# A change to a kernel

A Trainium2 kernel in raw Bass. Each change is traced through the code before it is run; then its result is given, and at the end why.

## The inputs

From the reference program:

~~~python
kernel_name = 'mk_decoder_postln_d1_seqx_r4_22a964'
~~~

The reference program's inputs, by name, type and shape:

~~~text
x: float32 [32, 256, 256]
ctx_1024: float32 [32, 120, 256]
L0_attn_latent_w: float32 [256, 72]
L0_attn_latent_b: float32 [72]
L0_attn_Wd_w: float32 [16, 256, 72]
L0_attn_Wd_b: float32 [16, 72]
L0_attn_out_w: float32 [1152, 256]
L0_attn_out_b: float32 [256]
L0_xattn_Wq: float32 [256, 16, 64]
L0_xattn_Wk: float32 [256, 16, 64]
L0_xattn_Wv: float32 [256, 16, 64]
L0_xattn_Wo: float32 [16, 64, 256]
L0_ffn_gate_w: float32 [16, 256]
L0_ffn_Wg: float32 [16, 512, 256]
L0_ffn_Wu: float32 [16, 512, 256]
L0_ffn_Wd: float32 [16, 256, 512]
L0_ffn_Ws_g: float32 [512, 256]
L0_ffn_Ws_u: float32 [512, 256]
L0_ffn_Ws_d: float32 [256, 512]
~~~

## The kernel

This version passes the check below. Parts that the changes do not touch are left out, as marked.

~~~python
from collections import namedtuple
from contextlib import ExitStack
import numpy as np
import concourse.bass as bass
from concourse import mybir
F32 = mybir.dt.float32
F32R = mybir.dt.float32r
U32 = mybir.dt.uint32
ALU = mybir.AluOpType
ACT = mybir.ActivationFunctionType
AXIS = mybir.AxisListType
P = 128
B, T, C = 32, 256, 256
# ... lines 14 to 47 left out
def upto(J, g, per=1, more=0):
    return J * (BODY * per) + (per * (g + 1) + more)
def upto_seq(J, b, per=1, more=0):
    return J * (SEQS * per) + (per * (b + 1) + more)
def upto_pair(J, pr, per=1, more=0):
    return J * (SEQS // 2 * per) + (per * (pr + 1) + more)
def upto_two(J, b, per=1, more=0):
# ... lines 55 to 63 left out
def over_bodies(eng, body, first, end, after, begin=0):
    for J in range(begin, first):
# ... lines 66 to 69 left out
    for J in range(end, after):
        body(J)
def three(pe, out, stat_hi, stat_lo, mov_hi, mov_lo, start, stop):
    pe.matmul(out, stat_hi, mov_hi, start=start, stop=False, skip_group_check=True)
    pe.matmul(out, stat_hi, mov_lo, start=False, stop=False, skip_group_check=True)
    return pe.matmul(out, stat_lo, mov_hi, start=False, stop=stop, skip_group_check=True)
def two(pe, out, stat_hi, stat_lo, mov_hi, mov_lo, start, stop):
    pe.matmul(out, stat_hi, mov_hi, start=start, stop=False, skip_group_check=True)
    rows = slice(0, AT + REST)
    return pe.matmul(out, stat_lo[rows], mov_lo[rows], start=False, stop=stop, skip_group_check=True)
Engines = namedtuple("Engines", "sync gpsimd tensor scalar vector")
class Alloc:
# ... lines 82 to 85 left out
    def sb(self, name, shape, dt=F32):
        return self.ctx.enter_context(self.nc.sbuf_tensor(f"{self.tag}_{name}", shape, dt))
    def split(self, name, shape):
        return self.sb(name + "_hi", shape, F32R), self.sb(name + "_lo", shape, F32R)
    def sem(self, name):
        self.sems.append(self.nc.alloc_semaphore(name=f"{self.tag}_{name}"))
# ... lines 92 to 95 left out
def f32(ap):
    return ap.bitcast(F32)
# ... lines 98 to 105 left out
def upto_slot(J, g, per=1, more=0):
    return J * (SA_BODY * per) + (per * (g + 1) + more)
def upto_group(J, c, per=1, more=0):
    return J * (SA_GROUPS * per) + (per * (c + 1) + more)
def upto_row(J, c, i, per=1, more=0):
    return J * (2 * SA_GROUPS * per) + (per * (2 * c + i + 1) + more)
def upto_tile(J, t, per=1, more=0):
# ... lines 113 to 125 left out
def moves(piece):
    _, first, end, _ = piece
# ... lines 128 to 134 left out
class CrossAhead:
    def __init__(self, al, first):
# ... lines 137 to 141 left out
        with ExitStack() as lent:
            self.w = {n: tuple(lent.enter_context(al.nc.sbuf_tensor(f"cross_{n}_{part}", self.shapes[n], F32R)) for part in ("hi", "lo"))
# ... lines 144 to 152 left out
        return [part[:].rearrange("p k n -> p (k n)") for part in self.w[CROSS[n]]]
def self_attention(nc, al, bank, ident, cross, d):
    x_hi, x_lo = al.split("xT", [P, 2, KC, 2, T])
    q_tile = al.sb("q_tile", [P, 2, 2, 2, T], F32R)
    q = al.sb("q", [P, RING, 2, 2, 2, T], F32R)
    kvT = al.sb("kvT", [P, 2, T])
    kvT_a, kvT_b = al.sb("kvT_a", [P, 2, 2, T], F32R), al.sb("kvT_b", [P, 2, 2, T], F32R)
    wd_hi, wd_lo = al.split("wd", [P, KC, H * L])
    lw_hi, lw_lo = al.split("lw", [P, KC, P])
    xT_raw = al.sb("xT_raw", [P, KC, 2, T])
    ow = al.sb("ow", [P, 2, H * C], F32R)
    qbias, lbias, hbias = al.sb("qbias", [P, QT]), al.sb("lbias", [P, 1]), al.sb("hbias", [P, DIRECT])
    minus_low = al.sb("minus_low", [P, 1])
    mask = al.sb("mask", [P, 3, P])
    kv_hi, kv_lo = al.split("kv", [P, 2, 2, TT, P])
    shift = al.sb("shift", [P, RING, 4])
    total = al.sb("total", [P, RING, 4])
    inverse = al.sb("inverse", [P, RING, 4])
    with ExitStack() as first:
        first.enter_context(nc.sbuf_tensor("sa_between", [P, (RING + 4) * 2 * 3 * P - 2 * KC * DIRECT * P], F32))
        wh_hi, wh_lo = (first.enter_context(nc.sbuf_tensor(f"sa_wh_{n}", [P, KC, DIRECT * P], F32R)) for n in ("hi", "lo"))
        wd_raw = first.enter_context(nc.sbuf_tensor("sa_wd_raw", [P, KC, H * L], F32))
        lw_raw = first.enter_context(nc.sbuf_tensor("sa_lw_raw", [P, KC, P], F32))
        wh_raw = first.enter_context(nc.sbuf_tensor("sa_wh_raw", [P, KC, DIRECT * P], F32))
        used = KC * (H * L + P + DIRECT * P)
        first.enter_context(nc.sbuf_tensor("sa_below", [P, 4 * RING * T + 2 * TT * C - used], F32))
        ow_raw = first.enter_context(nc.sbuf_tensor("sa_ow_raw", [P, OW_RING, 2, 2 * C], F32))
    prob = al.sb("prob", [P, RING, 2, 3 * P])
    pT_hi, pT_lo = al.split("pT", [P, 2, 2, 3 * P])
    y_hi, y_lo = al.split("y", [P, RING, 2, T])
    x_res = al.sb("x_res", [P, 2, TT, C])
    res = al.sb("res", [P, 2, TT, C])
    x1 = al.sb("x1", [P, 2, TT, C])
    al.sb("behind", [P, 2 * H * C - 4 * RING * T - 3 * 2 * TT * C])
    obias, half = al.sb("obias", [P, C]), al.sb("half", [P, TT])
    stats, meanvar = al.sb("stats", [P, 2, TT, 6]), al.sb("meanvar", [P, 2, TT, 2])
    var_eps, rstd = al.sb("var_eps", [P, 2, TT]), al.sb("rstd", [P, 2, TT])
    Q, SC, TR, PV, O = bank[0], bank[1:3], bank[3:5], bank[5], bank[6:8]
    HEAD = Q, O[1], *TR, O[0], PV
    def first_body(J):
        return isinstance(J, int) and J == 0
    def heads_at(J, m):
        n = HEAD_SLOT.index(m) if first_body(J) and m in HEAD_SLOT else None
        return [(h, h // 2, h % 2) for h in (2 * n, 2 * n + 1)] if n is not None else []
    def skipped(J, t, h):
        return first_body(J) and t < QT and h < DIRECT
    def kv_bank(J, c):
        return PV if isinstance(J, int) and SA_GROUPS * J + c == 0 else Q
    lw_in, bias_in, w_hi, w_lo, const = al.sem("lw_in"), al.sem("bias_in"), al.sem("w_hi"), al.sem("w_lo"), al.sem("const")
    wd_in = [al.sem(f"wd_in{n}") for n in range(WD_PARTS)]
    owhi_done, ow_done, obias_in = al.sem("owhi_done"), al.sem("ow_done"), al.sem("obias_in")
    ow_in = [al.sem(f"ow_in{n}") for n in range(OW_RING)]
    xT_in = al.sem("xT_in")
    res_in = [al.sem(f"res_in{i}") for i in range(2)]
    x1_out, o_mm, o_read = cross.x1_out, cross.o_mm, cross.o_read
    q_in = [al.sem(f"q_in{i}") for i in range(2)]
    wh_in, head_mm, head_hi, head_lo, head_dup = (
        [al.sem(f"wh_in{n}") for n in range(DIRECT // 2)], al.sem("head_mm"), al.sem("head_hi"), al.sem("head_lo"), al.sem("head_dup"))
    xhi_done, xlo_done, xres_done = al.sem("xhi_done"), al.sem("xlo_done"), al.sem("xres_done")
    kvT_mm, kvT_done, kvTa_done, kvTb_done = al.sem("kvT_mm"), al.sem("kvT_done"), al.sem("kvTa_done"), al.sem("kvTb_done")
    kv_tr, kvhi_done, kv_done = al.sem("kv_tr"), al.sem("kvhi_done"), al.sem("kv_done")
    ydup_done = al.sem("ydup_done")
    q_mm, qhi_done, qlo_done = al.sem("q_mm"), al.sem("qhi_done"), al.sem("qlo_done")
    s_mm, s_read, exp_done = al.sem("s_mm"), al.sem("s_read"), al.sem("exp_done")
    inv_done, p_done = al.sem("inv_done"), al.sem("p_done")
    p_tr, pThi_done, pTlo_done = al.sem("p_tr"), al.sem("pThi_done"), al.sem("pTlo_done")
    pv_mm, yhi_done, ylo_done = al.sem("pv_mm"), al.sem("yhi_done"), al.sem("ylo_done")
    st_done, mv_done, ve_done, rstd_done, x1_done = (
        al.sem("st_done"), al.sem("mv_done"), al.sem("ve_done"), al.sem("rstd_done"), al.sem("x1_done"))
    spare_dve, spare_pool, spare_sp = cross.spare["dve"], cross.spare["pool"], cross.spare["sp"]
    def wd_part(n):
        return slice(n * H * L // WD_PARTS, (n + 1) * H * L // WD_PARTS)
    def wh_part(n):
        return slice(n * 2 * P, (n + 1) * 2 * P)
    KV_MM, KV_TR = 0, 1
    Q_SLOT, Q_SLOT_FIRST = (2, 3, 5, 6, 8, 9, 11, 12, 14), (None, None, None, 6, 8, 10, 12, 13, 14)
# ... lines 229 to 236 stand in the diff
    READ, STATS, RSTD, X1 = (LAST + OL + 1, LAST + OL + 2), (GROUP + 14, 2 * GROUP + 2), (GROUP + 15, 2 * GROUP + 3), (2 * GROUP + 2, 2 * GROUP + 5)
    CROSS_SPLIT = (6, 7, 8)
    OW_LOAD, OW_HI, WO_LOAD = {3: 6, 4: 13, 5: 15, 6: 17, 7: 19}, (None, 10, 12, 14, 16, 18, 20, 22), 2 * GROUP - 4
    def tile_at(J, m):
        slots = Q_SLOT_FIRST if isinstance(J, int) and J == 0 and m < GROUP else Q_SLOT
        return m // GROUP * QT + slots.index(m % GROUP) if m % GROUP in slots else None
    def ow_pair(p):
        return ow[:, :, 2 * p * C:2 * (p + 1) * C], ow_raw[:, p % OW_RING]
    def due(J, m, at):
        return [((m - at[i]) // GROUP, i) for i in range(2) if (m - at[i]) % GROUP == 0 and group_exists(J, (m - at[i]) // GROUP)]
    def sync(sp):
        def load_wd(n):
            sp.dma_start(wd_raw[:, :, wd_part(n)], d["wd"].rearrange("(k p) n -> p k n", p=P)[:, :, wd_part(n)]).then_inc(wd_in[n], 16)
        def load_xT(J, c):
            for i in range(2):
                sp.dma_start(xT_raw[:, :, i], d["xT"][J * (2 * SA_GROUPS) + (2 * c + i)].rearrange("(k p) t -> p k t", p=P)).then_inc(xT_in, 16)
        def load_ow(p):
            for a, name in enumerate(("ow_a", "ow_b")):
                sp.dma_start(ow_raw[:, p % OW_RING, a], d[name][:, 2 * p * C:2 * (p + 1) * C]).then_inc(ow_in[p % OW_RING], 16)
        def load_wh(n):
            sp.dma_start(wh_raw[:, :, wh_part(n)], d["wh"].rearrange("(k p) n -> p k n", p=P)[:, :, wh_part(n)]).then_inc(wh_in[n], 16)
        load_xT(0, 0)
        sp.dma_start(lw_raw[:], d["lw"].rearrange("(k p) n -> p k n", p=P)).then_inc(lw_in, 16)
        load_wh(0)
        for to, name in ((lbias, "lbias"), (hbias, "hbias"), (qbias, "qbias")):
            sp.dma_start(to[:], d[name]).then_inc(bias_in, 16)
        sp.sem_inc(q_in[0], 16 * (TILE_MOVES[0] + TILE_MOVES[2]))
        sp.sem_inc(q_in[1], 16 * (TILE_MOVES[1] + sum(moves(piece) for piece in pieces(3) if piece[0] < DIRECT)))
        load_wh(1)
        load_ow(0)
        load_wd(1)
        load_wh(2)
        load_wd(2)
        load_wd(3)
        load_wd(0)
        load_ow(1)
        load_ow(2)
        sp.dma_start(obias[:], d["obias"]).then_inc(obias_in, 16)
        sp.wait_ge(const, 8)
        def load_cross():
            for i in range(2):
                sp.wait_ge(x1_out[i], 16)
                sp.dma_start(cross.x_raw[:, i], d["x1"][i].rearrange("(t p) c -> p t c", p=P)).then_inc(cross.x_in[i], 16)
                sp.dma_start(cross.cT_raw[:, :, i], d["ctxT"][i].rearrange("(k p) s -> p k s", p=P)).then_inc(cross.c_in, 16)
            sp.wait_ge(q_mm, QT * GROUPS)
            for n in range(len(CROSS) - 1):
                sp.dma_start(cross.raw[n].rearrange("p (k n) -> p k n", k=KC),
                             d[CROSS[n]].rearrange("(k p) n -> p k n", p=P)).then_inc(cross.w_in[n], 16)
        def slot(J, m):
            if isinstance(J, int) and J == SA_BODIES and m == 0:
                load_cross()
            c, u = m // GROUP, m % GROUP
            t = tile_at(J, m)
            if t is not None and group_exists(J, c):
                j = t % QT
                need_alone(sp, qlo_done, upto_tile(J, t), spare_sp)
                need(sp, s_mm, upto_slot(J, c * GROUP + 2 * (pieces(j)[-1][0] // 2 - RING) + 1, 2))
                for h, lo, end, row in pieces(j):
                    if skipped(J, t, h):
                        continue
                    n, r, hh = end - lo, h // 2 % RING, h % 2
                    landed = q_in[t % 2]
                    sp.dma_start(f32(q[lo:end, r, hh]), f32(q_tile[row:row + n, t % 2])).then_inc(landed, 16)
                    if end > REST:
                        at = max(lo, REST)
                        sp.dma_start(f32(q[L + at - REST:L + end - REST, r, hh, 0]),
                                     f32(q_tile[row + at - lo:row + n, t % 2, 0])).then_inc(landed, 16)
                    if lo < REST:
                        to = min(end, REST)
                        sp.dma_start(f32(q[AT + lo:AT + to, r, hh, 1]), f32(q_tile[row:row + to - lo, t % 2, 0])).then_inc(landed, 16)
            if u == X_NEXT and group_exists(J, c + 1):
                need(sp, xlo_done, upto_row(J, c, 1))
                load_xT(J, c + 1)
            if first_body(J):
                for p, at in OW_LOAD.items():
                    if m == at:
                        sp.wait_ge(ow_done, p - OW_RING + 1)
                        load_ow(p)
            if isinstance(J, int) and J == 0 and m == WO_LOAD:
                sp.dma_start(cross.raw[-1], d["wo"]).then_inc(cross.w_in[-1], 16)
            for c, i in due(J, m, RES_IN):
                need(sp, o_read, upto_row(J, c, i - 2))
                sp.dma_start(x_res[:, i], d["x"][J * (2 * SA_GROUPS) + (2 * c + i)].rearrange("(t p) c -> p t c", p=P)).then_inc(res_in[i], 16)
            for c, i in due(J, m, X1):
                need(sp, x1_done, upto_row(J, c, i, TT))
# ... lines 322 to 331 stand in the diff
        pool.affine_select(out=minus_low[:], in_=minus_low[:], compare_op=ALU.is_ge, fill=0.0, base=-L,
                           pattern=[[0, 1]], channel_multiplier=1).then_inc(const, 1)
        pool.affine_select(out=mask[:, 0], in_=mask[:, 0], compare_op=ALU.is_ge, fill=MASKED, base=0,
                           pattern=[[-1, P]], channel_multiplier=1).then_inc(const, 1)
        pool.affine_select(out=mask[:, 2], in_=mask[:, 2], compare_op=ALU.is_ge, fill=MASKED, base=0,
                           pattern=[[-1, P]], channel_multiplier=1).then_inc(const, 1)
        pool.wait_ge(const, 8)
        def split_x(J, c, i):
            need(pool, xhi_done, upto_row(J, c, i))
            pool.tensor_tensor(x_lo[:, c % 2, :, i], xT_raw[:, :, i], f32(x_hi[:, c % 2, :, i]), ALU.subtract).then_inc(xlo_done, 1)
        def slot(J, m):
            for h, r, hh in heads_at(J, m):
                pool.wait_ge(head_hi, h + 1)
                pool.tensor_scalar(q[AT:AT + REST, r, hh, 1], f32(q[0:REST, r, hh, 0]), 1.0, 1.0, ALU.mult, ALU.mult).then_inc(head_dup, 1)
                pool.wait_ge(head_dup, h + 1)
            g = m - IL
            if slot_exists(J, g):
                r = g % RING
                need_alone(pool, inv_done, upto_slot(J, g), spare_pool)
                for hh in range(2):
                    pool.tensor_scalar(prob[:, r, hh, 0:P], prob[:, r, hh, 0:P], inverse[:, r, 2 * hh:2 * hh + 1],
                                       1.0, ALU.mult, ALU.mult)
                    pool.tensor_scalar(prob[:, r, hh, P:3 * P], prob[:, r, hh, P:3 * P],
                                       inverse[:, r, 2 * hh + 1:2 * hh + 2], 1.0, ALU.mult, ALU.mult).then_inc(p_done, 1)
            g = m - PL
            if slot_exists(J, g):
                r = g % RING
                need(pool, p_done, at_most(upto_slot(J, m - IL, 2), 2 * B * NP))
                need_alone(pool, yhi_done, upto_slot(J, g), spare_pool)
                pool.tensor_scalar(y_lo[AT:AT + REST, r], f32(y_hi[0:REST, r]), 1.0, 1.0, ALU.mult, ALU.mult).then_inc(ydup_done, 1)
                need(pool, ydup_done, upto_slot(J, g))
            c, u = m // GROUP, m % GROUP
            if u == KV_MM and group_exists(J, c):
                need(pool, p_done, upto_slot(J, m - IL, 2))
                need_alone(pool, kvTa_done, upto_group(J, c), spare_pool)
                pool.tensor_scalar(kvT_b[0:L, c], f32(kvT_a[0:L, c]), 1.0, 1.0, ALU.mult, ALU.mult).then_inc(kvTb_done, 1)
                need(pool, kvTb_done, upto_group(J, c, 2, -1))
                pool.tensor_tensor(kvT_b[AT:AT + REST, c], kvT[0:REST], f32(kvT_b[0:REST, c]), ALU.subtract).then_inc(kvTb_done, 1)
                need(pool, kvTb_done, upto_group(J, c, 2))
            if u in X_SPLIT and group_exists(J, c + 1):
                split_x(J, c + 1, X_SPLIT.index(u))
            for c, i in due(J, m, X1):
                need(pool, x1_out[i], upto_group(J, c - 1, 16))
                need_alone(pool, rstd_done, upto_row(J, c, i), spare_pool)
                for t in range(TT):
                    pool.tensor_scalar(x1[:, i, t], res[:, i, t], meanvar[:, i, t, 0:1], rstd[:, i, t:t + 1],
                                       ALU.subtract, ALU.mult).then_inc(x1_done, 1)
            for c, i in due(J, m, RES):
                if isinstance(J, int) and J * SA_GROUPS + c == 0 and i == 0:
                    pool.wait_ge(obias_in, 16)
                need(pool, res_in[i], upto_group(J, c, 16))
                for t in range(TT):
                    pool.tensor_tensor(x_res[:, i, t], x_res[:, i, t], obias[:], ALU.add).then_inc(xres_done, 1)
                need(pool, xres_done, upto_row(J, c, i, TT))
            for c, i in due(J, m, RSTD):
                need(pool, ve_done, upto_row(J, c, i))
                pool.tensor_tensor(rstd[:, i], var_eps[:, i], half[:], ALU.pow).then_inc(rstd_done, 1)
        return slot
# ... lines 390 to 395 stand in the diff
            g = m - SL
            if slot_exists(J, g):
                c, p, i = g // GROUP, g % GROUP // 2, g % 2
                r, k = p % RING, c % 2
                if g % GROUP == 0:
                    need(pe, kvTa_done, upto_group(J, c))
                    need(pe, kvTb_done, upto_group(J, c, 2))
                if first_body(J) and c == 0 and i == 0 and p < DIRECT // 2:
                    pe.wait_ge(head_lo, 2 * p + 2)
                    pe.wait_ge(head_dup, 2 * p + 2)
                elif i == 0:
                    for t in (c * QT + p, c * QT + p + 1):
                        need(pe, q_in[t % 2], moved(J, t))
                for hh in range(2):
                    need(pe, s_read, upto_slot(J, g - 1, 4, 2 * hh - 2))
                    for t in range(TT):
                        tk, keys = slice(t * P, t * P + P), slice(0, (t + 1) * P)
                        mm = two(pe, SC[hh][:, t * T:t * T + (t + 1) * P], q[:, r, hh, 0, i, tk], q[:, r, hh, 1, i, tk],
                                 kvT_a[:, k, i, keys], kvT_b[:, k, i, keys], True, True)
                    mm.then_inc(s_mm, 1)
            c, u = m // GROUP, m % GROUP
            if u == KV_MM and group_exists(J, c):
                need(pe, xlo_done, upto_row(J, c, 1))
                need(pe, qlo_done, upto_tile(J, c * QT - 1))
                for k in range(KC):
                    mm = three(pe, kv_bank(J, c)[:], lw_hi[:, k], lw_lo[:, k], x_hi[:, c, k], x_lo[:, c, k], k == 0, k == KC - 1)
                mm.then_inc(kvT_mm, 1)
            for h, _, _ in heads_at(J, m):
                w = slice(h * P, h * P + P)
                if h // 2 == 2:
                    pe.wait_ge(w_lo, 5)
                if HEAD[h] is PV:
                    pe.wait_ge(kv_done, 1)
                for k in range(KC):
                    mm = three(pe, HEAD[h][:], wh_hi[:, k, w], wh_lo[:, k, w], x_hi[:, c, k], x_lo[:, c, k], k == 0, k == KC - 1)
                mm.then_inc(head_mm, 1)
            t = tile_at(J, m)
            if t is not None and group_exists(J, c):
                j = t % QT
                w = slice(j * P, j * P + P)
                if first_body(J) and t in SPLIT_BEFORE:
                    pe.wait_ge(w_lo, SPLIT_BEFORE[t])
                if j == 0 and kv_bank(J, c) is Q:
                    need(pe, kv_done, upto_group(J, c))
                elif first_body(J) and t == DIRECT // 2:
                    pe.wait_ge(head_lo, 1)
                else:
                    need(pe, qlo_done, upto_tile(J, t - 1))
                for k in range(KC):
                    mm = three(pe, Q[:], wd_hi[:, k, w], wd_lo[:, k, w], x_hi[:, c, k], x_lo[:, c, k], k == 0, k == KC - 1)
                mm.then_inc(q_mm, 1)
            g = m - PL
            if slot_exists(J, g):
                r, k, i = g % 2, g // GROUP % 2, g % 2
                if g % GROUP == 0:
                    need(pe, kv_done, upto_group(J, g // GROUP))
                need(pe, pTlo_done, upto_slot(J, g, 2))
                need(pe, ylo_done, upto_slot(J, g - 1))
                out = PV[:].rearrange("l (h t) -> l h t", h=2)
                three(pe, out, kv_hi[:, k, i, 0], kv_lo[:, k, i, 0], pT_hi[:, r, :, 0:T], pT_lo[:, r, :, 0:T], True, False)
                three(pe, out[:, :, P:T], kv_hi[:, k, i, 1], kv_lo[:, k, i, 1], pT_hi[:, r, :, T:3 * P],
                      pT_lo[:, r, :, T:3 * P], False, True).then_inc(pv_mm, 1)
            g = m - TL
            if slot_exists(J, g):
                r = g % RING
                for hh in range(2):
                    need(pe, p_done, upto_slot(J, g, 2, hh - 1))
                    need(pe, pTlo_done, upto_slot(J, g - 1, 2, hh - 1))
                    for n in range(3):
                        mm = pe.transpose(TR[hh][:, n * P:n * P + P], prob[:, r, hh, n * P:n * P + P], ident[:])
                    mm.then_inc(p_tr, 1)
            if u == KV_TR and group_exists(J, c):
                need(pe, kvT_done, upto_group(J, c, 2))
                for i in range(2):
                    for t in range(TT):
                        mm = pe.transpose(kv_bank(J, c)[:, i * T + t * P:i * T + t * P + P], kvT[:, i, t * P:t * P + P], ident[:])
                mm.then_inc(kv_tr, 1)
            g = m - OL
            if slot_exists(J, g):
# ... lines 475 to 477 left out
                if first_body(J) and c == 0 and i == 0:
# ... lines 479 to 489 left out
    def scalar(act):
        def split_weight(k):
            name, n = SPLITS[k]
            if name == "lw":
                act.wait_ge(lw_in, 16)
                act.activation(lw_hi[:], lw_raw[:], ACT.Copy).then_inc(w_hi, 1)
            elif name == "wh":
                act.wait_ge(wh_in[n], 16)
                act.activation(wh_hi[:, :, wh_part(n)], wh_raw[:, :, wh_part(n)], ACT.Copy).then_inc(w_hi, 1)
            else:
                act.wait_ge(wd_in[n], 16)
                act.activation(wd_hi[:, :, wd_part(n)], wd_raw[:, :, wd_part(n)], ACT.Copy).then_inc(w_hi, 1)
# ... lines 502 to 520 left out
        split_weight(0)
        split_x(0, 0, 1)
        split_weight(1)
        split_ow(0)
        act.wait_ge(bias_in, 48)
        def slot(J, m):
# ... lines 527 to 547 left out
            if slot_exists(J, g):
                r = g % RING
                need(act, pv_mm, upto_slot(J, g))
                if first_body(J) and g == 0:
                    act.wait_ge(w_lo, len(SPLITS))
                need(act, o_mm, upto_slot(J, g - RING))
                act.activation(y_hi[:, r].rearrange("l h t -> l (h t)"), PV[:], ACT.Copy).then_inc(yhi_done, 1)
            g = m - TL
            if slot_exists(J, g):
                r = g % 2
                for hh in range(2):
                    need(act, p_tr, upto_slot(J, g, 2, hh - 1))
                    if hh == 0:
                        need(act, pv_mm, upto_slot(J, g - 2))
                    act.activation(pT_hi[:, r, hh], TR[hh][:, 0:3 * P], ACT.Copy).then_inc(pThi_done, 1)
            if isinstance(J, int) and J == SA_BODIES and m in CROSS_SPLIT:
                split_cross(CROSS_SPLIT.index(m), 0)
            if u == KV_TR and group_exists(J, c):
                need(act, kv_tr, upto_group(J, c))
                need(act, pv_mm, upto_slot(J, (c - 1) * GROUP - 1))
                act.activation(kv_hi[:, c].rearrange("p i t l -> p (i t l)"), kv_bank(J, c)[:], ACT.Copy).then_inc(kvhi_done, 1)
            g = m - SL
            if slot_exists(J, g):
                r = g % RING
                for hh in range(2):
                    for t in range(TT):
                        n = 2 * hh + t
                        need(act, s_read, upto_slot(J, g, 4, n - 3))
                        cols = slice(0, P) if t == 0 else slice(P, 3 * P)
                        act.activation(prob[:, r, hh, cols], prob[:, r, hh, cols], ACT.Exp, bias=shift[:, r, n:n + 1],
                                       scale=-1.0, accum_out=total[:, r, n:n + 1]).then_inc(exp_done, 1)
            if u in X_SPLIT and group_exists(J, c + 1):
                split_x(J, c + 1, X_SPLIT.index(u))
            if first_body(J):
                for k, at in SPLIT_SLOT.items():
                    if m == at:
                        split_weight(k)
                if m in OW_HI:
                    split_ow(OW_HI.index(m))
            if isinstance(J, int) and J == SA_BODIES and m in CROSS_SPLIT:
                split_cross(CROSS_SPLIT.index(m), 1)
        return slot
    def vector(dve):
        def split_weight(k):
            name, n = SPLITS[k]
            hi, lo, raw, cols = {"lw": (lw_hi, lw_lo, lw_raw, slice(None)), "wh": (wh_hi, wh_lo, wh_raw, n is not None and wh_part(n)),
                                 "wd": (wd_hi, wd_lo, wd_raw, n is not None and wd_part(n))}[name]
            dve.wait_ge(w_hi, k + 1)
            dve.tensor_tensor(lo[:, :, cols], raw[:, :, cols], f32(hi[:, :, cols]), ALU.subtract).then_inc(w_lo, 1)
        def split_ow(p):
            part, raw = ow_pair(p)
            dve.wait_ge(owhi_done, p + 1)
            dve.scalar_tensor_tensor(out=part, in0=f32(part), scalar=minus_low[:, 0:1], in1=raw,
                                     op0=ALU.mult, op1=ALU.add).then_inc(ow_done, 1)
        def split_cross(n, k):
            at = slice(k * H * DH, (k + 1) * H * DH)
            hi, lo = cross.flat(n)
            dve.wait_ge(cross.w_hi, KC * n + k + 1)
            dve.scalar_tensor_tensor(out=lo[:, at], in0=cross.raw[n][:, at], scalar=CROSS_SCALE if CROSS[n] == "wq" else 1.0,
                                     in1=f32(hi[:, at]), op0=ALU.mult, op1=ALU.subtract).then_inc(cross.w_lo, 1)
        def split_first_x(i):
            dve.wait_ge(xhi_done, i + 1)
            dve.tensor_tensor(x_lo[:, 0, :, i], xT_raw[:, :, i], f32(x_hi[:, 0, :, i]), ALU.subtract).then_inc(xlo_done, 1)
        dve.sem_inc(qlo_done, DIRECT // 2)
        split_first_x(0)
        split_weight(0)
        split_first_x(1)
        split_weight(1)
        dve.wait_ge(const, 8)
        split_ow(0)
        def slot(J, m):
            c, u = m // GROUP, m % GROUP
            g = m - SL
            if slot_exists(J, g):
                r = g % RING
                need(dve, p_tr, upto_slot(J, g - RING, 2))
                for hh in range(2):
                    need_alone(dve, s_mm, upto_slot(J, g, 2, hh - 1), spare_dve)
                    for t in range(TT):
                        n = 2 * hh + t
                        cols = slice(0, P) if t == 0 else slice(P, 3 * P)
                        dve.tensor_tensor_reduce(
                            out=prob[:, r, hh, cols], in0=SC[hh][:, t * T:t * T + (t + 1) * P],
                            in1=mask[:].rearrange("p a s -> p (a s)")[:, cols], scale=-SELF_SCALE, scalar=-MASKED,
                            op0=ALU.add, op1=ALU.min, accum_out=shift[:, r, n:n + 1]).then_inc(s_read, 1)
            g = m - IL
            if slot_exists(J, g):
                r = g % RING
                need(dve, exp_done, upto_slot(J, g, 4))
                dve.reciprocal(inverse[:, r], total[:, r]).then_inc(inv_done, 1)
            for h, r, hh in heads_at(J, m):
                dve.wait_ge(head_hi, h + 1)
                dve.scalar_tensor_tensor(out=q[0:L, r, hh, 1].rearrange("p i t -> p (i t)"), in0=HEAD[h][0:L], scalar=hbias[0:L, h:h + 1],
                                         in1=f32(q[0:L, r, hh, 0].rearrange("p i t -> p (i t)")),
                                         op0=ALU.add, op1=ALU.subtract).then_inc(head_lo, 1)
            t = tile_at(J, m)
            if t is not None and group_exists(J, c):
                j = t % QT
                need(dve, qhi_done, upto_tile(J, t))
                dve.scalar_tensor_tensor(out=q_tile[:, t % 2, 1].rearrange("p i t -> p (i t)"), in0=Q[:], scalar=qbias[:, j:j + 1],
                                         in1=f32(q_tile[:, t % 2, 0].rearrange("p i t -> p (i t)")),
                                         op0=ALU.add, op1=ALU.subtract).then_inc(qlo_done, 1)
            if u == KV_MM and group_exists(J, c):
                need(dve, kvT_done, upto_group(J, c, 2))
                dve.scalar_tensor_tensor(out=kvT_a[:, c], in0=f32(kvT_a[:, c]), scalar=minus_low[:, 0:1], in1=kvT[:],
                                         op0=ALU.mult, op1=ALU.add).then_inc(kvTa_done, 1)
            g = m - PL
            if slot_exists(J, g):
                r = g % RING
                need(dve, yhi_done, upto_slot(J, g))
                dve.tensor_tensor(y_lo[0:AT, r].rearrange("l h t -> l (h t)"), PV[0:AT, :],
                                  f32(y_hi[0:AT, r].rearrange("l h t -> l (h t)")), ALU.subtract).then_inc(ylo_done, 1)
            g = m - TL
            if slot_exists(J, g):
                r = g % 2
                for hh in range(2):
                    need(dve, pThi_done, upto_slot(J, g, 2, hh - 1))
                    dve.tensor_tensor(pT_lo[:, r, hh], TR[hh][:, 0:3 * P], f32(pT_hi[:, r, hh]),
                                      ALU.subtract).then_inc(pTlo_done, 1)
            if isinstance(J, int) and J == SA_BODIES and m in CROSS_SPLIT:
                split_cross(CROSS_SPLIT.index(m), 0)
            if u == KV_TR and group_exists(J, c):
                need(dve, kvhi_done, upto_group(J, c))
                dve.tensor_tensor(kv_lo[:, c].rearrange("p i t l -> p (i t l)"), kv_bank(J, c)[:],
                                  f32(kv_hi[:, c].rearrange("p i t l -> p (i t l)")), ALU.subtract).then_inc(kv_done, 1)
            last = isinstance(J, int) and J == SA_BODIES
            for c, i in due(J, m, (READ[0], READ[0]) if last else READ):
                need(dve, o_mm, upto_slot(J, c * GROUP + LAST + i))
                need(dve, xres_done, upto_row(J, c, i, TT))
                dve.tensor_tensor(res[:, i].rearrange("p t c -> p (t c)"), O[i][:, 0:TT * C],
                                  x_res[:, i].rearrange("p t c -> p (t c)"), ALU.add).then_inc(o_read, 1)
            for c, i in due(J, m, STATS):
                need(dve, o_read, upto_row(J, c, i))
                for t in range(TT):
                    dve.bn_stats(stats[:, i, t], res[:, i, t]).then_inc(st_done, 1)
                need_alone(dve, st_done, upto_row(J, c, i, TT), spare_dve)
                for t in range(TT):
                    dve.bn_aggr(meanvar[:, i, t], stats[:, i, t]).then_inc(mv_done, 1)
# ... lines 686 to 692 stand in the diff
                    split_ow(OW_HI.index(m - 1))
            if isinstance(J, int) and J == SA_BODIES and m in CROSS_SPLIT:
                split_cross(CROSS_SPLIT.index(m), 1)
        return slot
    done = {"const": Later(const, 8), "xT_in": Later(xT_in, 32 * GROUPS), "res_in": [Later(res_in[i], 16 * GROUPS) for i in range(2)],
            "kvT_mm": Later(kvT_mm, GROUPS), "kv_tr": Later(kv_tr, GROUPS), "q_mm": Later(q_mm, QT * GROUPS), "s_mm": Later(s_mm, 2 * B * NP),
            "p_tr": Later(p_tr, 2 * B * NP), "pv_mm": Later(pv_mm, B * NP), "xhi_done": Later(xhi_done, B), "kvhi_done": Later(kvhi_done, GROUPS),
            "qhi_done": Later(qhi_done, QT * GROUPS), "yhi_done": Later(yhi_done, B * NP), "kvTa_done": Later(kvTa_done, GROUPS),
            "kv_done": Later(kv_done, GROUPS), "qlo_done": Later(qlo_done, QT * GROUPS), "ylo_done": Later(ylo_done, B * NP),
            "inv_done": Later(inv_done, B * NP), "st_done": Later(st_done, B * TT), "mv_done": Later(mv_done, B * TT),
            "ve_done": Later(ve_done, B), "rstd_done": Later(rstd_done, B), "xres_done": Later(xres_done, B * TT), "x1_done": Later(x1_done, B * TT)}
    return Engines(sync, gpsimd, tensor, scalar, vector), done
def cross_attention(nc, al, bank, ident, weight_of, token_of, first, cross, d):
    al.sb("cross", [P, len(CROSS) * 2 * KC * H * DH])
    w, x_raw, cT_raw = cross.w, cross.x_raw, cross.cT_raw
    cT_hi = al.sb("cT_hi", [P, KC, 2, S], F32R)
    al.sb("between", [P, 2 * T - KC * 2 * S])
    cT_lo = al.sb("cT_lo", [P, KC, 2, S], F32R)
    xT_hi, xT_lo = al.split("xT", [P, 2, KC, T])
    q_hi, q_lo = al.split("q", [P, RING, T])
    v_hi, v_lo = al.split("v", [S, 2, NP, 3 * DH])
    k_hi, k_lo = al.split("k", [P, 2, NP, 2 * S])
    prob = al.sb("prob", [P, RING, TT, 2, S])
    shift = al.sb("shift", [P, RING, TT * 2])
    total = al.sb("total", [P, RING, TT * 2])
    inverse = al.sb("inverse", [P, RING, TT * 2])
    pT_hi, pT_lo = al.split("pT", [S, RING, 2, T])
    c_hi, c_lo = al.split("c", [P, RING, T])
    gate = al.sb("gate", [P, KC, 2, E], F32R)
    gate_raw = al.sb("gate_raw", [P, KC, E])
    half = al.sb("half", [P, TT])
    first_token = al.sb("first_token", [CAP, SEQS, BODIES])
    logits_T = al.sb("logits_T", [2 * E, T])
    logits = al.sb("logits", [P, SEQS, TT, E])
    best, rows_total, rows_inverse = al.sb("best", [P, SEQS * TT]), al.sb("rows_total", [P, SEQS * TT]), al.sb("rows_inverse", [P, SEQS * TT])
    ex = al.sb("ex", [P, SEQS * TT, E])
    score = al.sb("score", [P, TT, SEQS * E])
    left = al.sb("left", [SEQS * E, T])
    value, index = al.sb("value", [SEQS * E, CAP]), al.sb("index", [SEQS * E, CAP], U32)
    index_f = al.sb("index_f", [SEQS * E, CAP])
    x_res, res = al.sb("x_res", [P, TT, C]), al.sb("res", [P, TT, C])
    stats, meanvar = al.sb("stats", [P, TT, 6]), al.sb("meanvar", [P, TT, 2])
    var_eps, rstd = al.sb("var_eps", [P, TT]), al.sb("rstd", [P, TT])
    x2 = al.sb("x2", [P, 2, TT, C])
    x2T = al.sb("x2T", [P, 2, KC, T], F32R)
    XT, M, QK, SC, TR, CX, O = *bank[0:3], bank[3:5], *bank[5:8]
    def qk_bank(J, g):
        return O if isinstance(J, int) and J == 0 and 0 <= g < NP and g % 2 else QK
    def qk_before(J, g):
        return 2 if isinstance(J, int) and J == 0 and g < NP else 1
    def v_bank(J, b, n):
        return CX if isinstance(J, int) and J == 0 and b == 0 and n else M
    SCORES_T, VALUE_T, INDEX_T = XT[0:SEQS * E, 0:T], XT[0:CAP, SEQS * E:2 * SEQS * E], XT[0:CAP, 0:SEQS * E]
    GATE_T, LOGITS = M[0:2 * E, 0:T], M[:, T:T + TT * 2 * E]
    const, gate_in, gatehi_done, gate_done = al.sem("const"), al.sem("gate_in"), al.sem("gatehi_done"), al.sem("gate_done")
    x_in, c_in, res_in = cross.x_in, cross.c_in, al.sem("res_in")
    x2_out, x2T_out, o_mm, o_read, col_done = first.x2_out, first.x2T_out, first.o_mm, first.o_read, first.col_done
    chi_done, clo_done = al.sem("chi_done"), al.sem("clo_done")
    x_tr, xThi_done, xTlo_done = al.sem("x_tr"), al.sem("xThi_done"), al.sem("xTlo_done")
    v_mm, vhi_done, vlo_done = al.sem("v_mm"), al.sem("vhi_done"), al.sem("vlo_done")
    k_mm, khi_done, klo_done = al.sem("k_mm"), al.sem("khi_done"), al.sem("klo_done")
    q_mm, qhi_done, qlo_done = al.sem("q_mm"), al.sem("qhi_done"), al.sem("qlo_done")
    s_mm, max_done, exp_done = al.sem("s_mm"), al.sem("max_done"), al.sem("exp_done")
    inv_done, p_done = al.sem("inv_done"), al.sem("p_done")
    p_tr, pThi_done, pTlo_done = al.sem("p_tr"), al.sem("pThi_done"), al.sem("pTlo_done")
    cx_mm, cxhi_done, cxlo_done = al.sem("cx_mm"), al.sem("cxhi_done"), al.sem("cxlo_done")
    st_done, mv_done, ve_done, rstd_done, x2_done = (
        al.sem("st_done"), al.sem("mv_done"), al.sem("ve_done"), al.sem("rstd_done"), al.sem("x2_done"))
    x2_tr, x2Thi_done, x2Tlo_done = al.sem("x2_tr"), al.sem("x2Thi_done"), al.sem("x2Tlo_done")
    g_mm, gT_done, g_tr, g_done = al.sem("g_mm"), al.sem("gT_done"), al.sem("g_tr"), al.sem("g_done")
    soft, soft_exp, score_done = al.sem("soft"), al.sem("soft_exp"), al.sem("score_done")
    s_tr, left_done, top, found, as_float = al.sem("s_tr"), al.sem("left_done"), al.sem("top"), al.sem("found"), al.sem("as_float")
    iv_tr, first_done = al.sem("iv_tr"), al.sem("first_done")
    spare_dve, spare_pool, spare_act, spare_pe, spare_sp = (first.spare[n] for n in ("dve", "pool", "act", "pe", "sp"))
    QL, SL, IL, TL, CL, OL = 2, 4, 5, 6, 8, 10
    NORM, X2T, GATE = 18, 20, 21
    SOFT = (SEQS - 1) * NP + GATE + 1
# ... lines 770 to 817 left out
    def gpsimd(pool):
        def first_values():
            pool.wait_ge(cross.o_mm, B * NP)
            pool.wait_ge(cross.w_lo, KC * (len(CROSS) - 1))
            pool.memset(half[:], -0.5).then_inc(const, 1)
            zeros = [k_hi[0:DH, :, :, S:2 * S], k_lo[0:DH, :, :, S:2 * S], k_hi[DH:P, :, :, 0:S], k_lo[DH:P, :, :, 0:S],
                     v_hi[:, :, :, DH:2 * DH], v_lo[:, :, :, DH:2 * DH]]
            for n, t in enumerate(zeros):
                pool.wait_ge(const, n + 1)
                pool.memset(f32(t), 0.0).then_inc(const, 1)
            pool.wait_ge(const, 7)
# ... lines 829 to 868 left out
    def tensor(pe):
        first_use = {1: (cross.w_lo, KC), QL: (cross.w_lo, KC * (len(CROSS) - 1)), SL: (const, 5), QL + 1: (cross.o_read, B), CL: (const, 7),
                     OL: (cross.w_lo, KC * (len(CROSS) - 1) + 1), GATE: (gate_done, 1)}
        def slot(J, m):
# ... lines 873 to 927 left out
            if step_exists(J, g):
# ... lines 929 to 932 left out
                Q, K = qk_bank(J, g)[:, 0:T], qk_bank(J, g)[:, T:T + 2 * S]
# ... lines 934 to 961 left out
            if step_exists(J, g):
# ... lines 963 to 965 left out
                for hh in range(2):
                    for t in range(TT):
                        mm = pe.transpose(TR[0:S, hh * T + t * P:hh * T + t * P + P], prob[:, r, t, hh], ident[:])
# ... lines 969 to 977 left out
            if m % NP == GATE % NP and seq_exists(J, (m - GATE) // NP):
# ... lines 979 to 981 left out
                for k in range(KC):
                    both = gate[:, k].rearrange("p h e -> p (h e)")
                    for h in range(2):
                        mm = pe.matmul(GATE_T, both, x2T[:, h, k], start=k == 0 and h == 0, stop=k == KC - 1 and h == 1,
                                       skip_group_check=True)
# ... lines 987 to 1004 left out
    def scalar(act):
        def slot(J, m):
# ... lines 1007 to 1057 left out
            if step_exists(J, g):
# ... lines 1059 to 1061 left out
                act.activation(pT_hi[:, r].rearrange("s h t -> s (h t)"), TR[0:S, :], ACT.Copy).then_inc(pThi_done, 1)
# ... lines 1063 to 1099 left out
    def vector(dve):
        def slot(J, m):
# ... lines 1102 to 1160 left out
            if step_exists(J, g):
                r = g % RING
                need(dve, pThi_done, upto(J, g))
                dve.tensor_tensor(pT_lo[:, r].rearrange("s h t -> s (h t)"), TR[0:S, :],
# ... lines 1165 to 1332 left out
def experts(al, bank, ident, weight_of, token_of, ahead, first, done, d):
# ... lines 1334 to 1353 left out
    sg, su, sd = ((hi, lo) for _, hi, lo in ahead.shared)
# ... lines 1355 to 1361 left out
    const, shared_lo = done["const"], al.sem("shared_lo")
# ... lines 1363 to 1371 left out
    def starts(J, b, n=0):
        return isinstance(J, int) and 2 * J + b == n
    def n_of(J, n, per=1, more=0):
# ... lines 1375 to 1403 left out
    def sync(sp):
        def part(J, n, f):
            if f == 0:
# ... lines 1407 to 1420 left out
                if isinstance(J, int) and J == 1 and n == 2:
                    sp.wait_ge(first.o_mm, B * NP)
                    for k, ((raw, _, _), name) in enumerate(zip(ahead.shared, ("sg", "su", "sd"))):
# ... lines 1424 to 1448 left out
    def gpsimd(pool):
# ... lines 1450 to 1495 left out
        def shared():
            pool.memset(half[:], -0.5).then_inc(const.own, 1)
            need(pool, const, 1)
            over_bodies(pool, shared_body, 2, B // 2, B // 2 + 2)
        return part, shared
    def tensor(pe):
        def split_done(J, n, part):
            e, _ = of_chunk(J, n)
# ... lines 1504 to 1510 left out
        def part(J, m, f):
            n = m - GL
            if exists(J, n) and f < FT:
                i, (e, _) = n % 2, of_chunk(J, n)
# ... lines 1515 to 1548 left out
        def down_half(n, second):
            if exists(0, n):
                i, (e, _) = n % 2, of_chunk(0, n)
# ... lines 1552 to 1567 left out
        def down(J, n):
            if exists(J, n):
                i, (e, _) = n % 2, of_chunk(J, n)
# ... lines 1571 to 1619 left out
    def scalar(act):
# ... lines 1621 to 1627 left out
        def part(J, m, f):
# ... lines 1629 to 1644 left out
            if f == ROWS:
                if isinstance(J, int) and J == 1 and m == 3:
                    act.wait_ge(ahead.shared_in, 48)
                    for raw, hi, _ in ahead.shared:
# ... lines 1649 to 1662 left out
        def evict(J, n):
            if exists(J, n):
                i, (_, c) = n % 2, of_chunk(J, n)
# ... lines 1666 to 1697 left out
    def vector(dve):
# ... lines 1699 to 1737 left out
        def evict(J, n):
            if exists(J, n):
                i, (_, c) = n % 2, of_chunk(J, n)
# ... lines 1741 to 1795 left out
def program(nc, d):
    with ExitStack() as ctx:
        al = Alloc(nc, ctx, "all")
        bank = [ctx.enter_context(nc.psum_tensor(f"bank{i}", [P, 512], F32)) for i in range(8)]
# ... lines 1800 to 1803 left out
        with nc.Block() as block:
            @block.gpsimd
            def _(pool):
# ... lines 1807 to 1820 left out
        with nc.Block() as block:
            @block.sync
            def _(sp):
# ... lines 1824 to 1827 left out
            def _(pool):
# ... lines 1829 to 1832 left out
            def _(pe):
# ... lines 1834 to 1837 left out
            def _(act):
# ... lines 1839 to 1842 left out
            def _(dve):
# ... lines 1844 to 1846 left out
def kernel(**inputs):
# ... lines 1848 to 1875 left out
    for name, v in laid.items():
# ... lines 1877 to 1884 left out
~~~

## The check

Each version is built for the chip and then run in the instruction-level simulator with its race detector on. The run must end, and the outputs must be finite and agree with the reference within bounds. A version can fail by a data race, a semaphore race, a deadlock, NaN or inf, wrong values, a read of memory that it has not written, or a refusal by the build. The simulator fills memory that was never written with NaN and refuses most reads of bytes that still belong to an earlier tile.

## Change 1, to the kernel above

~~~diff
--- before.py
+++ after.py
@@ -229,8 +229,10 @@
     HEAD_SLOT = (1, 2, 7)
     SPLITS = ("lw", None), ("wh", 0), ("wh", 1), ("wd", 1), ("wh", 2), ("wd", 2), ("wd", 3), ("wd", 0)
     SPLIT_SLOT = {2: 0, 3: 2, 4: 3, 5: 6, 6: 8, 7: 9}
+    SPLIT_LO_SLOT = {2: 0, 3: 2, 4: 3, 5: 7, 6: 9, 7: 10}
     SPLIT_BEFORE = {3: 4, 4: 6, 5: 6, 6: 7, 7: 7, 8: 7, QT: 8}
     X_NEXT, X_SPLIT = 3, (8, 11)
+    WARM = 11
     SL, IL, TL, PL, OL = 6, 7, 8, 10, 12
     LAST = GROUP - 2
     RES_IN, RES = (13, 14), (GROUP + 6, GROUP + 9)
@@ -322,10 +324,10 @@
                 sp.dma_start(d["x1"][J * (2 * SA_GROUPS) + (2 * c + i)].rearrange("(t p) c -> p t c", p=P), x1[:, i]).then_inc(x1_out[i], 16)
         return slot
     def gpsimd(pool):
+        pool.memset(f32(kvT_b[:]), 0.0).then_inc(const, 1)
         pool.memset(mask[:], 0.0).then_inc(const, 1)
         pool.memset(half[:], -0.5).then_inc(const, 1)
         pool.memset(minus_low[:], -1.0).then_inc(const, 1)
-        pool.memset(f32(kvT_b[:]), 0.0).then_inc(const, 1)
         pool.wait_ge(const, 4)
         pool.memset(f32(q[64:96, :, :, 1]), 0.0).then_inc(const, 1)
         pool.wait_ge(const, 5)
@@ -390,6 +392,9 @@
     def tensor(pe):
         first_use = {KV_MM: (w_lo, 1), HEAD_SLOT[0]: (w_lo, 2), HEAD_SLOT[1]: (w_lo, 3)}
         pe.sem_inc(q_mm, DIRECT // 2)
+        pe.wait_ge(const, 1)
+        for _ in range(WARM):
+            pe.matmul(TR[0][:], kvT_b[:, 0, 0, 0:P], kvT_b[:, 0].rearrange("p i t -> p (i t)"), start=True, stop=True, skip_group_check=True)
         def slot(J, m):
             if isinstance(J, int) and J == 0 and m in first_use:
                 pe.wait_ge(*first_use[m])
@@ -686,7 +691,7 @@
                 need(dve, mv_done, upto_row(J, c, i, TT))
                 dve.tensor_scalar(var_eps[:, i], meanvar[:, i, :, 1], EPS, None, ALU.add).then_inc(ve_done, 1)
             if first_body(J):
-                for k, at in SPLIT_SLOT.items():
+                for k, at in SPLIT_LO_SLOT.items():
                     if m == at:
                         split_weight(k)
                 if m - 1 in OW_HI:
~~~

### Trace

1. The hunks, in order.
 - Constants: `SPLIT_LO_SLOT = {2: 0, 3: 2, 4: 3, 5: 7, 6: 9, 7: 10}` and `WARM = 11` are new; `SPLIT_SLOT` stays.
 - Pool: `memset(f32(kvT_b[:]), 0.0)` moves from fourth to first among the first four memsets that increment `const`.
 - PE: a wait `const >= 1`, then 11 matmuls that read `kvT_b[:, 0]` and write `TR[0]` (bank 3).
 - DVE: the slot loop over `split_weight(k)` uses the new dict, moving k = 5, 6, 7 from slots 6, 8, 9 to 7, 9, 10. This delays `w_lo` and the readings of `wd_raw`.

2. Pool memsets. The four still give `const` 4 before `pool.wait_ge(const, 4)`, and the total of 8 is unchanged. Could `const >= 1` on PE be met by a different memset than that of `kvT_b`? All four are on Pool, whose queue the Trainium skill calls strict FIFO. Each core finishes its share of one instruction before starting the next, and completion needs all eight cores, so the first increment belongs to `kvT_b`. The memset covers both `c` indices on all 128 partitions, so the warm read is of written bytes.

3. Warm matmul operands. The stationary `kvT_b[:, 0, 0, 0:P]` is [128, 128] F32R; the moving operand is [128, 2·256] = [128, 512] F32R; the output is 512 fp32 = 2 KiB, one bank. These are the sizes a matmul allows.

4. Is a warm read of `kvT_b` overtaken by a later write? The first later write is `pool.tensor_scalar(kvT_b[0:L, c], ...)`, behind `need_alone(pool, kvTa_done, ...)`. DVE's `kvTa_done` follows `kvT_done`, whose data come from the `kvT_mm` matmuls, later on PE. The Trainium skill states that matmuls complete in program order, so the reads are over by then. On bank 3 the next writer is head 2 (`HEAD[2]` is `TR[0]`), also PE, with `start=True`; its readers wait on that head's semaphores. No race appears here.

5. DVE timing against PE. `w_lo` reaches 2 before the slots; k=2 in slot 0 makes 3, k=3 in slot 2 makes 4, k=4 in slot 3 makes 5, k=5 in slot 7 makes 6, k=6 in slot 9 makes 7, k=7 in slot 10 makes 8. PE needs: t=3 at slot 6 needs 4, t=4 at slot 8 needs 6, t=5 at slot 10 needs 6, t=6 at slot 12 needs 7, and t=QT in the next group needs 8. Head pair 2 at slot 7 needs 5. Each count is produced in an earlier DVE slot, so the PE waits fit.

6. ACT also waits on this semaphore: `if first_body(J) and g == 0: act.wait_ge(w_lo, len(SPLITS))`, which is 8, directly before `act.activation(y_hi[:, r]..., PV[:], ACT.Copy).then_inc(yhi_done, 1)`. Who supplies the eighth increment, and what precedes it? It comes from `split_weight(7)`, now at m == 10, in the `first_body` block near the end of DVE's slot.

7. Earlier in that same DVE slot, `g = m - PL` is 10 - 10 = 0. That gives `need(dve, yhi_done, upto_slot(J, g))`, with `upto_slot(0, 0)` = 1. DVE therefore stops until `yhi_done` is 1 with `w_lo` at 7. ACT's first `y_hi` copy is what raises `yhi_done` to 1, and it stands behind `w_lo >= 8`. The line setting `g` for that ACT block is left out, but it does not matter: the copy with g == 0 has the wait before it, whatever slot it is in.

8. Could another increment close the gap? The printed increments of `w_lo` are only those in DVE's `split_weight`: two in the preamble and six from the dict. `cross.w_lo` is another semaphore. With the old dict, k=7 ran at the end of slot 9, before the `yhi_done` wait of slot 10, so ACT's 8 arrived. Now ACT waits for DVE and DVE waits for ACT.

9. The rest stalls too: PE's slot for g=1 needs `ylo_done` 1, which is behind DVE's stuck wait, and Pool's `ydup_done` work needs `yhi_done`. Nothing breaks the cycle.

10. Weighing: the warm-up and the memset move hold up. The moved eighth split forms a two-engine cycle in slot 10 of the first body, on every schedule and before any output. The forecast is a hang, with ACT at `w_lo >= 8` and DVE at `yhi_done >= 1`.

Verdict before the run: it deadlocks (chance of passing: 3 in 100).

### Result

The version deadlocked.

~~~text
DeadlockException: Deadlock detected!
simulate(): machine quiescent with 22 timeline(s) still parked — deadlock:
  core 0 I-130: parked on SemWait { wait: SyncWait { sync_type: semaphore, id: 171, ant_name: Some("sa_qlo_done"), wait_mode: sem_ge_imm, wait_value: Some(7), wait_reg: None }, receive_overhead_ns: 0 }
  core 0 I-2106: parked on SemWait { wait: SyncWait { sync_type: semaphore, id: 181, ant_name: Some("sa_yhi_done"), wait_mode: sem_ge_imm, wait_value: Some(1), wait_reg: None }, receive_overhead_ns: 8 }
  core 0 I-24602: parked on SemWait { wait: SyncWait { sync_type: semaphore, id: 134, ant_name: Some("sa_w_lo"), wait_mode: sem_ge_imm, wait_value: Some(8), wait_reg: None }, receive_overhead_ns: 8 }
  core 0 I-32126: parked on SemWait { wait: SyncWait { sync_type: semaphore, id: 181, ant_name: Some("sa_yhi_done"), wait_mode: sem_ge_imm, wait_value: Some(1), wait_reg: None }, receive_overhead_ns: 7 }
  core 0 I-6654: parked on SemWait { wait: SyncWait { sync_type: semaphore, id: 182, ant_name: Some("sa_ylo_done"), wait_mode: sem_ge_imm, wait_value: Some(1), wait_reg: None }, receive_overhead_ns: 29 }
[cut]
~~~

## Trying a fix

Steps 6 to 8 of the trace found this fault. `sa_w_lo` at 8 is ACT's wait and `sa_yhi_done` at 1 includes DVE's; the entry `7: 10` closes the cycle. The eighth split must precede the `yhi_done` wait in DVE's slot 10. The printed message is cut.

~~~diff
--- before.py
+++ after.py
@@ -230,5 +230,5 @@
     SPLITS = ("lw", None), ("wh", 0), ("wh", 1), ("wd", 1), ("wh", 2), ("wd", 2), ("wd", 3), ("wd", 0)
     SPLIT_SLOT = {2: 0, 3: 2, 4: 3, 5: 6, 6: 8, 7: 9}
-    SPLIT_LO_SLOT = {2: 0, 3: 2, 4: 3, 5: 7, 6: 9, 7: 10}
+    SPLIT_LO_SLOT = {2: 0, 3: 2, 4: 3, 5: 7, 6: 9, 7: 9}
     SPLIT_BEFORE = {3: 4, 4: 6, 5: 6, 6: 7, 7: 7, 8: 7, QT: 8}
     X_NEXT, X_SPLIT = 3, (8, 11)
~~~

DVE now issues k=6 and k=7, in that order, at the end of slot 9, so `w_lo` reaches 8 before its `yhi_done` wait in slot 10. ACT's matching `w_hi` splits come in slots 8 and 9. PE's printed needs still fit, and no space changes. The delayed k=5 and k=6 keep their slots. The remaining risk is a fault in the warm-up matmuls, or in left-out waits, that the deadlock hid; it looks small. Chance of passing: 90 in 100.

The patched version passed the check.

The pass confirms that `7: 9` ends the deadlock and that the check finds no other fault once it is gone; the patched version was not run on a chip. The patch cures the fault, because the eighth increment again stands ahead of DVE's slot 10 wait. It gives up the one-slot delay of k = 7 and keeps the warm-up, the moved memset and the delays of k = 5 and 6. Within slot 10, the split would have to stand ahead of the `PL` block.

## Why change 1 failed

The deciding rule is in the code: an engine's queue runs in order, so an increment must not stand behind a wait that depends on it through another engine. Before the change, `SPLIT_SLOT` placed the last split at the end of slot 9, ahead of the `PL` block of the next slot. The Trainium skill calls unsatisfiable semaphore waits a cause of hangs, so a chip would hang too; not run.

The trace in hindsight. The trace's forecast was right, and steps 6 to 8 decided it. One wording in step 6 is inexact: the wait on `w_lo` is not directly before the `y_hi` copy, since `need(act, o_mm, upto_slot(J, g - RING))` stands between them. For g = 0 that asks for no positive count, so the conclusion is unaffected. Step 7 avoided the left-out line that sets ACT's `g`. The result agrees with step 9, and the pass of the patched version bears out step 10's judgement that the warm-up and the memset move hold up.

To carry over. When a semaphore increment is moved later in an engine's queue, check every wait of that engine that it now stands behind, and whether what satisfies that wait depends, directly or through other engines, on the moved increment.
